# First product of each trip in the GpSimd stream of the Sturm-count eigenvalue loop

A Trainium2 kernel in raw Bass, reviewed for correctness before it was run.

## The reference

~~~python
import numpy as np
import jax
import jax.numpy as jnp
def _softmax(x, axis=-1):
    return jax.nn.softmax(x, axis=axis)
def _gelu(x):
    return jax.nn.gelu(x, approximate=True)
def _silu(x):
    return jax.nn.silu(x)
def _sigmoid(x):
    return jax.nn.sigmoid(x)
def _layernorm(x, axis=-1, eps=1e-05):
    m = jnp.mean(x, axis=axis, keepdims=True)
    v = jnp.var(x, axis=axis, keepdims=True)
    return (x - m) / jnp.sqrt(v + eps)
def _scatter_add(tgt, idx, src, axis=0):
    return tgt.at[idx].add(src)
def _segment_sum(src, seg, n):
    return jax.ops.segment_sum(src, seg, n)
kernel_name = 'mk_adj_preln_d4_adj_r2_a49517'
def setup_inputs(seed: int=0):
    np.random.seed(seed)
    _w = jnp.asarray
    def _rec_inputs():
        import jax
        import jax.numpy as jnp
        _gk = jax.random.key(seed)
        x = -0.0003929 + 0.9999 * jax.random.normal(jax.random.fold_in(_gk, 1), (8, 1024, 128), jnp.float32)
        _w = (1.0 + jnp.arange(1024, dtype=jnp.float32)) ** (-0.5)
        _w = _w / _w.mean()
        _pij = jnp.clip(0.0078125 * _w[:, None] * _w[None, :], 0.0, 1.0)
        _a = jax.random.uniform(jax.random.fold_in(_gk, 2), (1024, 1024)) < _pij
        _a = jnp.logical_or(_a, jnp.swapaxes(_a, -1, -2))
        _a = jnp.logical_or(_a, jnp.eye(1024, dtype=bool))
        _af = _a.astype(jnp.float32)
        _af = _af * jax.random.uniform(jax.random.fold_in(_gk, 3), (1024, 1024), jnp.float32, 0.05, 1)
        adj = _af
        return (x, adj)
    x, adj = _rec_inputs()
    def _L0_gnn_setup():
        import jax, jax.numpy as jnp
        import numpy as np
        EPS = 1e-05
        def _batchnorm(x, gamma, beta):
            mu = jnp.mean(x, axis=0)
            var = jnp.var(x, axis=0)
            return (x - mu) * jax.lax.rsqrt(var + EPS) * gamma + beta
        key = jax.random.key(seed)
        ks = jax.random.split(key, 4)
        b, n, d, h, o = (32, 1024, 128, 256, 128)
        features = jax.random.normal(ks[0], (b, n, d), dtype=jnp.float32)
        A = jax.random.uniform(ks[1], (n, n), dtype=jnp.float32)
        lim1 = float(np.sqrt(6.0 / (d + h)))
        W1 = jax.random.uniform(ks[2], (h, d), minval=-lim1, maxval=lim1, dtype=jnp.float32)
        b1 = jnp.zeros((h,), jnp.float32)
        lim2 = float(np.sqrt(6.0 / (h + o)))
        W2 = jax.random.uniform(ks[3], (o, h), minval=-lim2, maxval=lim2, dtype=jnp.float32)
        b2 = jnp.zeros((o,), jnp.float32)
        g1 = jnp.ones((h,), jnp.float32)
        be1 = jnp.zeros((h,), jnp.float32)
        g2 = jnp.ones((o,), jnp.float32)
        be2 = jnp.zeros((o,), jnp.float32)
        return {'features': features, 'A': A, 'W1': W1, 'b1': b1, 'g1': g1, 'be1': be1, 'W2': W2, 'b2': b2, 'g2': g2, 'be2': be2}
    _L0_gnn_all = _L0_gnn_setup()
    _L0_gnn_in = {k: v for k, v in _L0_gnn_all.items() if k in ('W1', 'b1', 'g1', 'be1', 'W2', 'b2', 'g2', 'be2')}
    del _L0_gnn_all
    def _L1_gnn_setup():
        import jax, jax.numpy as jnp
        import numpy as np
        B, N, C, D = (8, 1024, 128, 128)
        NEG = -1e+16
        key = jax.random.key(seed)
        k1, k2, k3, k4, k5 = jax.random.split(key, 5)
        inputs = jax.random.normal(k1, (B, N, C), dtype=jnp.float32)
        graph = jax.random.bernoulli(k2, 0.5, (N, N)).astype(jnp.float32)
        W = jax.random.normal(k3, (C, D), dtype=jnp.float32) * (1.0 / np.sqrt(C))
        b_lin = jax.random.normal(k4, (D,), dtype=jnp.float32) * 0.02
        b = jax.random.normal(k5, (D,), dtype=jnp.float32)
        return {'inputs': inputs, 'graph': graph, 'W': W, 'b_lin': b_lin, 'b': b}
    _L1_gnn_all = _L1_gnn_setup()
    _L1_gnn_in = {k: v for k, v in _L1_gnn_all.items() if k in ('W', 'b_lin', 'b')}
    del _L1_gnn_all
    def _L2_gnn_setup():
        import jax, jax.numpy as jnp
        import numpy as np
        B, N, D_IN, HID, D_OUT = (64, 512, 128, 128, 128)
        key = jax.random.key(seed)
        kf, ka, kw1, kw2 = jax.random.split(key, 4)
        features = jax.random.normal(kf, (B, N, D_IN), dtype=jnp.float32)
        A = jax.random.uniform(ka, (N, N), dtype=jnp.float32)
        A = 0.5 * (A + A.T)
        lim1 = float(np.sqrt(6.0 / (D_IN + HID)))
        lim2 = float(np.sqrt(6.0 / (HID + D_OUT)))
        W1 = jax.random.uniform(kw1, (D_IN, HID), minval=-lim1, maxval=lim1, dtype=jnp.float32)
        b1 = jnp.zeros((HID,), jnp.float32)
        W2 = jax.random.uniform(kw2, (HID, D_OUT), minval=-lim2, maxval=lim2, dtype=jnp.float32)
        b2 = jnp.zeros((D_OUT,), jnp.float32)
        return {'features': features, 'A': A, 'W1': W1, 'b1': b1, 'W2': W2, 'b2': b2}
    _L2_gnn_all = _L2_gnn_setup()
    _L2_gnn_in = {k: v for k, v in _L2_gnn_all.items() if k in ('W1', 'b1', 'W2', 'b2')}
    del _L2_gnn_all
    def _L3_gnn_setup():
        import jax, jax.numpy as jnp
        import numpy as np
        ALPHA = 0.2
        key = jax.random.key(seed)
        k1, k2, k3, k4 = jax.random.split(key, 4)
        B, N, Fin, Fout = (8, 1024, 128, 128)
        h = jax.random.normal(k1, (B, N, Fin), dtype=jnp.float32)
        adj = jax.random.randint(k2, (N, N), 0, 2).astype(jnp.float32)
        adj = jnp.maximum(adj, jnp.eye(N, dtype=jnp.float32))
        def xavier(k, shape, gain=1.414):
            fan_in, fan_out = (shape[0], shape[1])
            a = gain * np.sqrt(6.0 / (fan_in + fan_out))
            return jax.random.uniform(k, shape, dtype=jnp.float32, minval=-a, maxval=a)
        W = xavier(k3, (Fin, Fout))
        a = xavier(k4, (2 * Fout, 1))
        return {'h': h, 'adj_matrix': adj, 'W': W, 'a': a}
    _L3_gnn_all = _L3_gnn_setup()
    _L3_gnn_in = {k: v for k, v in _L3_gnn_all.items() if k in ('W', 'a')}
    del _L3_gnn_all
    return {'x': x, 'adj': adj, 'L0_gnn_W1': _L0_gnn_in['W1'], 'L0_gnn_b1': _L0_gnn_in['b1'], 'L0_gnn_g1': _L0_gnn_in['g1'], 'L0_gnn_be1': _L0_gnn_in['be1'], 'L0_gnn_W2': _L0_gnn_in['W2'], 'L0_gnn_b2': _L0_gnn_in['b2'], 'L0_gnn_g2': _L0_gnn_in['g2'], 'L0_gnn_be2': _L0_gnn_in['be2'], 'L1_gnn_W': _L1_gnn_in['W'], 'L1_gnn_b_lin': _L1_gnn_in['b_lin'], 'L1_gnn_b': _L1_gnn_in['b'], 'L2_gnn_W1': _L2_gnn_in['W1'], 'L2_gnn_b1': _L2_gnn_in['b1'], 'L2_gnn_W2': _L2_gnn_in['W2'], 'L2_gnn_b2': _L2_gnn_in['b2'], 'L3_gnn_W': _L3_gnn_in['W'], 'L3_gnn_a': _L3_gnn_in['a']}
def reference(x, adj, L0_gnn_W1, L0_gnn_b1, L0_gnn_g1, L0_gnn_be1, L0_gnn_W2, L0_gnn_b2, L0_gnn_g2, L0_gnn_be2, L1_gnn_W, L1_gnn_b_lin, L1_gnn_b, L2_gnn_W1, L2_gnn_b1, L2_gnn_W2, L2_gnn_b2, L3_gnn_W, L3_gnn_a):
    import jax
    import jax.numpy as jnp
    def _L0_gnn_ref(features, A, W1, b1, g1, be1, W2, b2, g2, be2):
        import jax, jax.numpy as jnp
        import numpy as np
        EPS = 1e-05
        def _batchnorm(x, gamma, beta):
            mu = jnp.mean(x, axis=0)
            var = jnp.var(x, axis=0)
            return (x - mu) * jax.lax.rsqrt(var + EPS) * gamma + beta
        b, n, d = features.shape
        A_norm = A + jnp.eye(n, dtype=A.dtype)
        deg = jnp.sum(A_norm, axis=0) + jnp.sum(A_norm, axis=1) - jnp.diagonal(A_norm)
        dinv = jax.lax.rsqrt(deg)
        A_hat = A_norm * dinv[:, None] * dinv[None, :]
        agg = jnp.einsum('nm,bmd->bnd', A_hat, features)
        x = agg.reshape(-1, d)
        h = jax.nn.relu(_batchnorm(x @ W1.T + b1, g1, be1))
        out = h @ W2.T + b2
        out = _batchnorm(out, g2, be2)
        return out.reshape(b, n, -1)
    def _L1_gnn_ref(inputs, graph, W, b_lin, b):
        import jax, jax.numpy as jnp
        import numpy as np
        B, N, C, D = (8, 1024, 128, 128)
        NEG = -1e+16
        h = jnp.einsum('bnc,cd->bnd', inputs, W) + b_lin
        scores = jnp.einsum('bnd,bmd->bnm', h, h) * graph[None, :, :]
        scores = jnp.where(scores == 0.0, NEG, scores)
        attention = jax.nn.softmax(scores, axis=2)
        return jnp.einsum('bnm,bmd->bnd', attention, h) + b
    def _L2_gnn_ref(features, A, W1, b1, W2, b2):
        import jax, jax.numpy as jnp
        import numpy as np
        B, N, D_IN, HID, D_OUT = (64, 512, 128, 128, 128)
        deg = jnp.sum(A, axis=0) + jnp.sum(A, axis=1) - jnp.diagonal(A)
        d_inv_sqrt = jnp.where(deg > 0, jax.lax.rsqrt(deg), 0.0)
        L = jnp.diag(deg) - A
        L_norm = d_inv_sqrt[:, None] * L * d_inv_sqrt[None, :]
        _, U = jnp.linalg.eigh(L_norm)
        agg = jnp.einsum('mn,bnd->bmd', U.T, features)
        h = jax.nn.relu(agg @ W1 + b1)
        out = h @ W2 + b2
        return jnp.einsum('nm,bmd->bnd', U, out)
    def _L3_gnn_ref(h, adj_matrix, W, a):
        import jax, jax.numpy as jnp
        import numpy as np
        ALPHA = 0.2
        Fout = W.shape[1]
        Wh = jnp.einsum('bnf,fo->bno', h, W)
        a1, a2 = (a[:Fout, 0], a[Fout:, 0])
        s1 = Wh @ a1
        s2 = Wh @ a2
        e = s1[:, :, None] + s2[:, None, :]
        e = jnp.where(e >= 0, e, ALPHA * e)
        e = jnp.where(adj_matrix[None] == 0, -jnp.inf, e)
        attention = jax.nn.softmax(e, axis=-1)
        h_prime = jnp.einsum('bij,bjo->bio', attention, Wh)
        return h_prime
    h = jnp.maximum(_layernorm(x, axis=-1), 0.0)
    x = x + _L0_gnn_ref(h, adj, L0_gnn_W1, L0_gnn_b1, L0_gnn_g1, L0_gnn_be1, L0_gnn_W2, L0_gnn_b2, L0_gnn_g2, L0_gnn_be2)
    h = jnp.maximum(_layernorm(x, axis=-1), 0.0)
    x = x + _L1_gnn_ref(h, adj, L1_gnn_W, L1_gnn_b_lin, L1_gnn_b)
    h = jnp.maximum(_layernorm(x, axis=-1), 0.0)
    x = x + _L2_gnn_ref(h, adj, L2_gnn_W1, L2_gnn_b1, L2_gnn_W2, L2_gnn_b2)
    h = jnp.maximum(_layernorm(x, axis=-1), 0.0)
    x = x + _L3_gnn_ref(h, adj, L3_gnn_W, L3_gnn_a)
    return x
_drawn_inputs = setup_inputs
def setup_inputs(seed=0):
    import zlib
    import numpy as np
    out = dict(_drawn_inputs(seed))
    spreads = {'L0_gnn_b1': (0.0, 0.8),
     'L0_gnn_g1': (1.0, 0.2),
     'L0_gnn_be1': (0.0, 0.1),
     'L0_gnn_b2': (0.0, 0.8),
     'L0_gnn_g2': (1.0, 0.2),
     'L0_gnn_be2': (0.0, 0.1),
     'L2_gnn_b1': (0.0, 0.1),
     'L2_gnn_b2': (0.0, 0.1)}
    factors = {'L1_gnn_b_lin': 4.829}
    for name, (base, spread) in spreads.items():
        noise = np.random.default_rng([zlib.crc32(name.encode()), seed]).standard_normal(out[name].shape)
        drawn = base * np.exp(spread * noise) if base else spread * noise
        out[name] = jnp.asarray(drawn.astype(out[name].dtype))
    for name, factor in factors.items():
        out[name] = (out[name] * factor).astype(out[name].dtype)
    return out
~~~

## The kernel before

This version passed the check below.

Parts that the change does not touch are left out, as marked.

~~~python
from contextlib import ExitStack, contextmanager
import concourse.bass as bass
from concourse import mybir
ALU = mybir.AluOpType
ACT = mybir.ActivationFunctionType
F32 = mybir.dt.float32
BF16 = mybir.dt.bfloat16
AX_X = mybir.AxisListType.X
P = 128
N = 1024
NT = N // P
RETIRED = []
@contextmanager
def semaphore(nc, name):
    handle = nc.alloc_semaphore(name=name)
    yield handle
    RETIRED.append(handle)
def recycle_semaphores(nc):
    nc.clear_and_free_semaphores(list(RETIRED))
    RETIRED.clear()
    nc.all_engine_barrier()
def load_adjacency(nc, S, adj, tag="0"):
    with semaphore(nc, "adj_loaded" + tag) as adj_loaded, nc.Block() as block:
# ... lines 24 to 29 left out
def build_constants(nc, S):
    with semaphore(nc, "filled") as filled, semaphore(nc, "selected") as selected, nc.Block() as block:
# ... lines 32 to 41 left out
def clear_reflectors(nc, S):
    with semaphore(nc, "v_cleared") as v_cleared, nc.Block() as block:
# ... lines 44 to 47 left out
def build_laplacian(nc, S, gcn=False):
    A, L, ident = S["adj"], S["L"], S["ident"]
    with ExitStack() as ctx:
        tag = "g" if gcn else "l"
        sem = lambda n: ctx.enter_context(semaphore(nc, tag + n))
        turned = [ctx.enter_context(nc.psum_tensor(f"{tag}lap_turned{k}", [P, 2, 512], F32)) for k in range(2)]
        drow = ctx.enter_context(nc.psum_tensor(tag + "lap_drow", [P, 2, 512], F32))
        st = ctx.enter_context(nc.sbuf_tensor(tag + "lap_stat", [P, 12, NT], F32))
        junk = ctx.enter_context(nc.sbuf_tensor(tag + "lap_junk", [P, N], F32))
        dg = ctx.enter_context(nc.sbuf_tensor(tag + "lap_diag", [P, NT, P], F32))
# ... lines 58 to 84 left out
        def _(dve):
# ... lines 86 to 116 left out
            for t in range(NT):
# ... lines 118 to 124 left out
                if gcn:
                    continue
                link(nc.vector.scalar_tensor_tensor(out=L[:, t, t * P:(t + 1) * P], in0=ident[:, :], scalar=dd[:, t:t + 1],
                                                    in1=L[:, t, t * P:(t + 1) * P], op0=ALU.mult, op1=ALU.add))
NB_P = 32
PADC = 5 * NB_P + 16
XC = N + 5 * NB_P + 1
def tridiagonalise(nc, S):
    A, V, ident, ones = S["L"], S["V"], S["ident"], S["ones"]
    dB, eB, hinv = S["dB"], S["eB"], S["hinv"]
    with ExitStack() as ctx:
        sem = lambda n: ctx.enter_context(semaphore(nc, "tri_" + n))
        sb = lambda n, s, d=F32: ctx.enter_context(nc.sbuf_tensor("tri_" + n, s, d))
        ps = lambda n, s: ctx.enter_context(nc.psum_tensor("tri_" + n, s, F32))
# ... lines 139 to 165 left out
        LP = P // NB_P
# ... lines 167 to 169 left out
        def chunks(b):
            T = NT - b
# ... lines 172 to 182 left out
        def _(pool):
# ... lines 184 to 192 left out
            for k, (b, it0, cnt, s0, s1) in enumerate(bodies):
                T = NT - b
# ... lines 195 to 212 left out
        def _(pe):
# ... lines 214 to 218 left out
            for k, (b, it0, cnt, s0, s1) in enumerate(bodies):
                T = NT - b
                with pe.Fori(0, cnt) as it:
# ... lines 222 to 259 left out
                    if k == last_body:
                        continue
                    pe.wait_ge(w_ready, s1 - s0)
                    for f in range(2):
# ... lines 264 to 274 left out
            S_ = bodies[last_body][4] - bodies[last_body][3]
# ... lines 276 to 284 left out
        def _(act):
            act.wait_ge(low_ready, 7)
            for k, (b, it0, cnt, s0, s1) in enumerate(bodies):
                T = NT - b
                with act.Fori(0, cnt) as it:
# ... lines 290 to 309 left out
                    W = s1 - s0
# ... lines 311 to 322 left out
        def _(dve):
            V_ = nc.vector
# ... lines 325 to 335 left out
            for k, (b, it0, cnt, s0, s1) in enumerate(bodies):
                T = NT - b
                act_t = slice(b, NT)
                with dve.Fori(0, cnt) as it:
# ... lines 340 to 349 left out
                    for s in range(s0, s1):
                        r = s - s0
                        X = xcol(b); H_ = Hw[:, s, 0:T]; z = zS[:, s, 0:T]
# ... lines 353 to 431 left out
                    if k == last_body:
                        continue
                    after(kk)
                    dve.wait_ge(x_ready, s1 - s0)
# ... lines 436 to 448 left out
            L_ = NB_P - 1
# ... lines 450 to 468 left out
EPS = 1e-5
NB = 8
D = 128
GR = NB * NT
def flat(ap):
    return ap.rearrange("p a c -> p (a c)")
def norm_relu(nc, S, tag):
    x, h = S["x"], S["h"]
    with ExitStack() as ctx:
        sem = lambda n: ctx.enter_context(semaphore(nc, f"ln{tag}_" + n))
        sb = lambda n, s: ctx.enter_context(nc.sbuf_tensor(f"ln{tag}_" + n, s, F32))
# ... lines 480 to 495 left out
        def _(dve):
            V = nc.vector
# ... lines 498 to 525 left out
def load_rows(nc, S, x):
    with semaphore(nc, "x_loaded") as x_loaded, nc.Block() as block:
# ... lines 528 to 532 left out
def store_rows(nc, S, out):
    with semaphore(nc, "out_stored") as out_stored, nc.Block() as block:
# ... lines 535 to 539 left out
def gcn_layer(nc, S, prm):
    x, h, aT = S["x"], S["h"], S["aT"]
    F2, CH, NC = 2, 512, 2 * NB
    with ExitStack() as ctx:
        sem = lambda n: ctx.enter_context(semaphore(nc, "gcn_" + n))
        sb = lambda n, s: ctx.enter_context(nc.sbuf_tensor("gcn_" + n, s, F32))
# ... lines 546 to 550 left out
        psA = [ctx.enter_context(nc.psum_tensor(f"gcn_psA{k}", [P, CH], F32)) for k in range(2)]
        psZ = [ctx.enter_context(nc.psum_tensor(f"gcn_psZ{k}", [P, CH], F32)) for k in range(4)]
        psT = [ctx.enter_context(nc.psum_tensor(f"gcn_psT{k}", [P, 4, P], F32)) for k in range(2)]
# ... lines 554 to 641 left out
        def _(dve):
            V = nc.vector
# ... lines 644 to 684 left out
def attention_layer(nc, S, prm, dot):
    x, h, adj, ident = S["x"], S["h"], S["adj"], S["ident"]
    tag = "dot_" if dot else "gat_"
    T = NT
    ALL = NB * T
    with ExitStack() as ctx:
        sem = lambda n: ctx.enter_context(semaphore(nc, tag + n))
        sb = lambda n, s: ctx.enter_context(nc.sbuf_tensor(tag + n, s, F32))
        ps = lambda n, s: ctx.enter_context(nc.psum_tensor(tag + n, s, F32))
# ... lines 694 to 705 left out
        PE_PARTS = {0: "turn h", 2: "g", 3: "gT", 5: "sums"}
        ACT_PARTS = {1: "hT", 4: "gT", 5: "s2"}
        DVE_PARTS = {2: "g", 5: "s1"}
# ... lines 709 to 721 left out
        def _(pe):
# ... lines 723 to 781 left out
            for G in range(ALL):
                if dot and G + 1 < ALL:
                    scores(G + 1)
                turn(G)
                if G:
                    weigh(G - 1)
                if G + T < ALL and G % T in PE_PARTS:
                    part(G // T + 1, PE_PARTS[G % T])
            weigh(ALL - 1)
        @block.scalar
        def _(act):
# ... lines 793 to 818 left out
            for G in range(ALL):
# ... lines 820 to 822 left out
                nc.scalar.activation(pr[:, G % 2, :], s[:, G % 2, :], ACT.Exp, bias=nm[:, G % T:G % T + 1], accum_out=sm[:, G % T:G % T + 1]).then_inc(ex_ready, 1)
                if not dot and G + 2 < ALL:
                    add(G + 2)
                for k in range(2):
                    act.wait_ge(p_turned, 2 * G + k + 1)
                    if k == 0 and G >= 2:
                        act.wait_ge(o_done, G - 1)
                    nc.scalar.activation(flat(pT[:, G % 2, 4 * k:4 * k + 4, :]), psP[k][:, :], ACT.Copy).then_inc(p_copied, 1)
                if G + T < ALL and G % T in ACT_PARTS:
                    part(G // T + 1, ACT_PARTS[G % T])
        @block.vector
        def _(dve):
            V = nc.vector
# ... lines 836 to 890 left out
            for G in range(ALL):
                process(G)
                if G >= 2:
                    collect(G - 2)
                if G + T < ALL and G % T in DVE_PARTS:
                    part(G // T + 1, DVE_PARTS[G % T])
            collect(ALL - 2)
            collect(ALL - 1)
            dve.wait_ge(o_added, ALL)
def spectral_layer(nc, S, prm):
    x, h, U, UT = S["x"], S["h"], S["U"], S["UT"]
    with ExitStack() as ctx:
        sem = lambda n: ctx.enter_context(semaphore(nc, "spec_" + n))
        sb = lambda n, s: ctx.enter_context(nc.sbuf_tensor("spec_" + n, s, F32))
        ps = lambda n, s: ctx.enter_context(nc.psum_tensor("spec_" + n, s, F32))
# ... lines 906 to 963 left out
        def _(dve):
            V = nc.vector
# ... lines 966 to 979 left out
def turn_matrix(nc, S, src, dst, tag):
    with ExitStack() as ctx:
        pst = [ctx.enter_context(nc.psum_tensor(f"{tag}_ps{k}", [P, 2, 512], F32)) for k in range(4)]
        done = ctx.enter_context(semaphore(nc, tag + "_done"))
        copied = [ctx.enter_context(semaphore(nc, tag + f"_copied{k}")) for k in range(2)]
# ... lines 985 to 1003 left out
def back_transform(nc, S):
    V_, U = S["V"], S["U"]
    with ExitStack() as ctx:
        sem = lambda n: ctx.enter_context(semaphore(nc, "bt_" + n))
        sb = lambda n, s: ctx.enter_context(nc.sbuf_tensor("bt_" + n, s, F32))
# ... lines 1009 to 1011 left out
        psG = [ctx.enter_context(nc.psum_tensor(f"bt_psG{k}", [P, 2, 512], F32)) for k in range(4)]
# ... lines 1013 to 1016 left out
        ROUNDS = 6
# ... lines 1018 to 1054 left out
                last.then_inc(c_done, 1)
                pe.wait_ge(c_copied, 2 * i + 2)
                pe.wait_ge(vt_copied, i + 1)
                for k, t in enumerate(range(b, NT)):
                    if k >= 2:
                        pe.wait_ge(u_sub, tiles_before(i) + k - 1)
                    for c in range(2):
                        last = nc.tensor.matmul(psG[2 + k % 2][:, c, :], vT[:, i % 2, t * P:(t + 1) * P], c2[:, c * 512:(c + 1) * 512], start=True, stop=True)
                    last.then_inc(u_done, 1)
        @block.gpsimd
        def _(pool):
            for b in range(NT):
                nc.gpsimd.tensor_copy(one[:, b, :], ident[:, :]).then_inc(sel, 1)
            pool.wait_ge(chain, 1)
            nc.gpsimd.affine_select(out=lowP[:, 0, :, :], in_=inv[:, 1, :, :], compare_op=ALU.is_gt, fill=0.0, base=0,
                                    pattern=[[0, NT], [-1, P]], channel_multiplier=1).then_inc(tri_ready, 1)
            nc.gpsimd.affine_select(out=upN[:, 0, :, :], in_=inv[:, 1, :, :], compare_op=ALU.is_gt, fill=0.0, base=0,
                                    pattern=[[0, NT], [1, P]], channel_multiplier=-1).then_inc(tri_ready, 1)
        @block.scalar
        def _(act):
            nc.scalar.activation(root[:, :], S["hinv"][:, :], ACT.Sqrt).then_inc(rooted, 1)
            for i, b in enumerate(reversed(range(NT))):
                act.wait_ge(vt_done, i + 1)
                nc.scalar.activation(vT[:, i % 2, b * P:N], flat(psG[0][:, :, :])[:, b * P:N], ACT.Copy).then_inc(vt_copied, 1)
        @block.vector
        def _(dve):
            V = nc.vector
            dve.wait_ge(rooted, 1)
            V.tensor_scalar(c1[:, :], root[:, :], 1e-30, None, ALU.max).then_inc(rooted, 1)
            dve.wait_ge(rooted, 2)
            V.reciprocal(c1[:, :], c1[:, :]).then_inc(rooted, 1)
            dve.wait_ge(rooted, 3)
            V.tensor_tensor(c1[:, :], c1[:, :], S["hinv"][:, :], ALU.mult).then_inc(rooted, 1)
            dve.wait_ge(rooted, 4)
            V.tensor_tensor(c1[:, :], c1[:, :], root[:, :], ALU.add).then_inc(rooted, 1)
            dve.wait_ge(rooted, 5)
            V.tensor_scalar(root[:, :], c1[:, :], 0.5, None, ALU.mult).then_inc(rooted, 1)
            dve.wait_ge(rooted, 6)
            V.tensor_tensor(V_[:, :, :], V_[:, :, :], root[:, :].unsqueeze(1).broadcast_to([P, NT, N]), ALU.mult).then_inc(scaled, 1)
            dve.wait_ge(gram_done, 1)
            V.tensor_copy(inv[:, 1, :, :], psG[0][:, :, :].rearrange("p a (c d) -> p (a c) d", d=P)).then_inc(chain, 1)
            dve.wait_ge(tri_ready, 2)
            dve.wait_ge(sel, NT)
            V.tensor_tensor(inv[:, 0, :, :], one[:, :, :], lowP[:, 0, :, :], ALU.subtract).then_inc(tri_ready, 1)
            v3 = lambda ps: ps[:, :, :].rearrange("p a (c d) -> p (a c) d", d=P)
            for r in range(ROUNDS):
                a = r % 2
                dve.wait_ge(mm, 2 * r + 1)
                V.tensor_copy(lowP[:, 1 - a, :, :], v3(psG[0])).then_inc(cp, 1)
                V.tensor_copy(upN[:, 1 - a, :, :], v3(psG[1])).then_inc(cp, 1)
                dve.wait_ge(mm, 2 * r + 2)
                V.tensor_copy(inv[:, 1 - a, :, :], v3(psG[2])).then_inc(cp, 1)
            n = 0
            for i, b in enumerate(reversed(range(NT))):
                dve.wait_ge(c_done, 2 * i + 1)
                V.tensor_copy(c1[:, :], flat(psG[1][:, :, :])).then_inc(c_copied, 1)
                dve.wait_ge(c_done, 2 * i + 2)
                V.tensor_copy(c2[:, :], flat(psG[1][:, :, :])).then_inc(c_copied, 1)
                for k, t in enumerate(range(b, NT)):
                    n += 1
                    dve.wait_ge(u_done, n)
                    V.tensor_tensor(U[:, t, :], U[:, t, :], flat(psG[2 + k % 2][:, :, :]), ALU.subtract).then_inc(u_sub, 1)
            dve.wait_ge(u_sub, n)
REFINE = 3
PTS = 7
GRP = 8
PACK = 8
KEEP = 1e-20
I32 = mybir.dt.int32
def eigenvalues(nc, S):
    dB, eB, nep, ne2p, lam, ident = S["dB"], S["eB"], S["nep"], S["ne2p"], S["lam"], S["ident"]
    HP = P // 2
    M = N // 2
    B = 2 * NT
    W = B * PTS
    HW = W // 2
    NG = M // GRP
    GRID = HP * W
    ROWS = 4
    FILLS = HP // ROWS
    NPASS = REFINE + 1
    with ExitStack() as ctx:
        sem = lambda n: ctx.enter_context(semaphore(nc, "ev_" + n))
        sb = lambda n, s, d=F32: ctx.enter_context(nc.sbuf_tensor("ev_" + n, s, d))
        a1 = sb("a1", [P, N + 1]); a2 = sb("a2", [P, N]); bd = sb("bound", [P, 4]); width = sb("width", [P, NPASS + 1])
        frac = sb("frac", [P, B, PTS]); grid = sb("grid", [P, W]); kth = sb("kth", [P, B]); kth8 = sb("kth8", [P, NT]); kbias = sb("kbias", [P, NT])
        x = sb("x", [P, B, PTS]); lo = sb("lo", [P, B]); base = sb("base", [P, 1])
        rowH = sb("rowH", [P, NG + 2, 2, GRP]); rowG = sb("rowG", [P, 2, 2, GRP]); shifted = sb("shifted", [P, 2, GRP, W]); past = sb("past", [P, GRP, W])
        seq = sb("seq", [P, 2, GRP + 2, W]); sgn = sb("sgn", [P, GRP + 1, W], BF16); same = sb("same", [P, GRP, W], BF16)
        u = sb("u", [P, W]); mx = sb("mx", [P, W]); um = sb("um", [P, W], BF16); none = sb("none", [P, GRP // 2 * W], BF16)
        Sg = sb("Sg", [P, W]); ge = sb("ge", [P, B, PTS]); nb = sb("nb", [P, B])
        swap = sb("swap", [P, P]); fold16 = sb("fold16", [P, P], BF16); top = sb("top", [P, 1]); bottom = sb("bottom", [P, 1])
        mid = sb("mid", [P, 4, W]); ms = sb("mid_sign", [P, 4, W])
        below = sb("below", [P, NT, FILLS]); idx = sb("idx", [P, NT]); idx2 = sb("idx2", [P, NT]); flat1 = sb("flat1", [P, ROWS * W]); junkV = sb("junkV", [P, ROWS * W]); junkA = sb("junkA", [P, ROWS * W])
        other = ctx.enter_context(nc.psum_tensor("ev_other", [P, 512], F32))[:, 0:2 * W].rearrange("p (s w) -> p s w", s=2)
        agree = ctx.enter_context(nc.psum_tensor("ev_agree", [P, 512], F32))[:, 0:GRP // 2 * W]
        turned = ctx.enter_context(nc.psum_tensor("ev_turned", [P, 512], F32))[:, 0:NT]
        pairs = [ctx.enter_context(nc.psum_tensor(f"ev_pairs{k}", [P, 512], F32)) for k in range(2)]
        spread = [ctx.enter_context(nc.psum_tensor(f"ev_spread{k}", [P, 512], F32))[:, 0:ROWS * W] for k in range(2)] + [bank[:, 0:ROWS * W] for bank in pairs]
        sums = [bank[:, 0:GRP // 2 * W] for bank in pairs]
        dummy = sb("dummy", [P, 2])
        setup, chain, tables, seq_ready, sgn_done, pass_ready, shifted_ready, summed, same_ready, opened, past_ready, ends_ready, swapped, middle_ready, signs_ready, halves_ready, folded, grid_ready, \
            spread_ready, evens, odds, idx_ready, idx_swapped, row_done = map(
                sem, ("setup", "chain", "tables", "seq_ready", "sgn_done", "pass_ready", "shifted_ready", "summed", "same_ready", "opened", "past_ready", "ends_ready", "swapped", "middle_ready", "signs_ready",
                      "halves_ready", "folded", "grid_ready", "spread_ready", "evens", "odds", "idx_ready", "idx_swapped", "row_done"))
        block = ctx.enter_context(nc.Block())
        xw = x[:, :, :].rearrange("p t m -> p (t m)")
        @block.gpsimd
        def _(pool):
            nc.gpsimd.iota(frac[:, :, :], pattern=[[0, B], [1, PTS]], base=1, channel_multiplier=0,
                           allow_small_or_imprecise_dtypes=True).then_inc(tables, 1)
            nc.gpsimd.iota(kth[:, :], pattern=[[P, B]], base=0, channel_multiplier=2,
                           allow_small_or_imprecise_dtypes=True).then_inc(tables, 1)
            nc.gpsimd.iota(kth8[:, :], pattern=[[2 * P, NT]], base=0, channel_multiplier=2,
                           allow_small_or_imprecise_dtypes=True).then_inc(tables, 1)
            nc.gpsimd.iota(grid[:, :], pattern=[[1, W]], base=1, channel_multiplier=W,
                           allow_small_or_imprecise_dtypes=True).then_inc(tables, 1)
            nc.gpsimd.memset(none[:, :], 0.0).then_inc(tables, 1)
            nc.gpsimd.memset(flat1[:, :], 1.0).then_inc(tables, 1)
            for q in range(NPASS):
                with pool.Fori(0, NG // PACK) as it:
                    pool.wait_ge(opened, it + (q * (NG // PACK) + 1))
                    for y in range(PACK):
                        for s in range(GRP):
                            at = y * (2 * GRP + 3) + 2 * (s - 1) if s else y * (2 * GRP + 3)
                            if at > 0:
                                pool.wait_ge(chain, at)
                            nc.gpsimd.tensor_scalar(past[:, s, :], seq[:, y % 2, s, :], rowG[:, y % 2, 1, s:s + 1], None, ALU.mult).then_inc(past_ready, 1)
        @block.scalar
        def _(act):
            nc.scalar.activation(dummy[:, 1:2], S["ones"][:, 0:1], ACT.Sign).then_inc(sgn_done, 1)
            def shift(z):
                for s in range(GRP):
                    last = nc.scalar.activation(shifted[:, z, s, :], xw, ACT.Identity, bias=rowG[:, z, 0, s:s + 1])
                last.then_inc(shifted_ready, 1)
            for q in range(NPASS):
                act.wait_ge(pass_ready, q + 1)
                for z in range(2):
                    shift(z)
                with act.Fori(0, NG // PACK) as it:
                    for y in range(PACK):
                        g = it * PACK + (q * NG + y)
                        act.wait_ge(seq_ready, g + 1)
                        nc.scalar.activation(sgn[:, :, :], seq[:, y % 2, 1:GRP + 2, :], ACT.Sign).then_inc(sgn_done, 1)
                        shift(y % 2)
                        act.wait_ge(summed, g + 1)
                        for h in range(2):
                            last = nc.scalar.activation(same[:, h * (GRP // 2):(h + 1) * (GRP // 2), :].rearrange("p s w -> p (s w)"), sums[h], ACT.Abs)
                        last.then_inc(same_ready, 1)
                act.wait_ge(middle_ready, q + 1)
                nc.scalar.activation(ms[:, :, :], mid[:, :, :], ACT.Sign).then_inc(signs_ready, 1)
                if q == 0:
                    act.wait_ge(grid_ready, 1)
                    for c in range(1, FILLS, 2):
                        act.wait_ge(spread_ready, c + 1)
                        for t in range(NT):
                            nc.scalar.activation(junkA[:, :], spread[c % 4], ACT.Sign, bias=kbias[:, t:t + 1], scale=-1.0, accum_out=below[:, t, c:c + 1]).then_inc(row_done, 1)
                            act.wait_ge(row_done, c // 2 * NT + t + 1)
                        nc.scalar.copy(dummy[:, 1:2], kbias[:, 0:1]).then_inc(odds, 1)
        @block.tensor
        def _(pe):
            pe.wait_ge(tables, 6)
            for q in range(NPASS):
                if q == 1:
                    pe.wait_ge(evens, FILLS // 2)
                    pe.wait_ge(odds, FILLS // 2)
                pe.wait_ge(sgn_done, q * NG + 2)
                nc.tensor.matmul(agree, fold16[:, :], none[:, :], start=True, stop=False, skip_group_check=True)
                with pe.Fori(0, NG // PACK) as it:
                    for y in range(PACK):
                        pe.wait_ge(sgn_done, it * PACK + (q * NG + y + 2))
                        for h in range(2):
                            for k in range(2):
                                last = nc.tensor.matmul(sums[h], S["ident16"][:, :], sgn[:, h * (GRP // 2) + k:(h + 1) * (GRP // 2) + k, :].rearrange("p s w -> p (s w)"),
                                                        start=(k == 0), stop=(k == 1))
                        last.then_inc(summed, 1)
                        pe.wait_ge(same_ready, it * PACK + (q * NG + y + 1))
                        for h in range(2):
                            nc.tensor.matmul(agree, fold16[:, :], same[:, h * (GRP // 2):(h + 1) * (GRP // 2), :].rearrange("p s w -> p (s w)"),
                                             start=False, stop=False, skip_group_check=True)
                pe.wait_ge(ends_ready, q + 1)
                nc.tensor.matmul(other, swap[:, :], seq[:, 0, 0:2, :], start=True, stop=True).then_inc(swapped, 1)
                pe.wait_ge(halves_ready, q + 1)
                nc.tensor.matmul(agree[:, 0:W], fold16[:, :], um[:, :], start=False, stop=True, skip_group_check=True).then_inc(folded, 1)
                if q == 0:
                    pe.wait_ge(grid_ready, 1)
                    for c in range(FILLS):
                        if c >= 4:
                            pe.wait_ge(odds if c % 2 else evens, (c - 4) // 2 + 1)
                        for r in range(ROWS):
                            i = c * ROWS + r
                            last = nc.tensor.matmul(spread[c % 4][:, r * W:(r + 1) * W], ident[:, i:i + 1].broadcast_to([P, P]), Sg[:, :], start=True, stop=True)
                        last.then_inc(spread_ready, 1)
                    pe.wait_ge(idx_ready, 1)
                    nc.tensor.matmul(turned, swap[:, :], idx[:, :], start=True, stop=True).then_inc(idx_swapped, 1)
        @block.vector
        def _(dve):
            n = [0]
            def link(ins):
                n[0] += 1
                ins.then_inc(setup, 1)
                dve.wait_ge(setup, n[0])
            V = nc.vector
            link(V.memset(nep[:, :], 0.0))
            link(V.tensor_scalar(nep[:, 1:N], eB[:, 0:N - 1], -1.0, None, ALU.mult))
            link(V.memset(ne2p[:, :], 0.0))
            link(V.scalar_tensor_tensor(out=ne2p[:, 1:N], in0=nep[:, 1:N], scalar=-1.0, in1=nep[:, 1:N], op0=ALU.mult, op1=ALU.mult))
            by_group = lambda a: a.rearrange("p (g s) -> p g s", s=GRP)
            link(V.memset(rowH[:, NG:NG + 2, :, :], 0.0))
            link(V.tensor_scalar(rowH[0:HP, 0:NG, 0, :], by_group(dB[0:HP, 0:M]), -1.0, None, ALU.mult))
            link(V.tensor_scalar(rowH[HP:P, NG - 1::-1, 0, ::-1], by_group(dB[HP:P, M:N]), -1.0, None, ALU.mult))
            link(V.tensor_copy(rowH[0:HP, 0:NG, 1, :], by_group(ne2p[0:HP, 0:M])))
            link(V.tensor_copy(rowH[HP:P, NG - 1::-1, 1, ::-1], by_group(ne2p[HP:P, M + 1:N + 1])))
            link(V.tensor_copy(swap[:, 0:HP], ident[:, HP:P]))
            link(V.tensor_copy(swap[:, HP:P], ident[:, 0:HP]))
            link(V.tensor_tensor(fold16[:, :], ident[:, :], swap[:, :], ALU.add))
            link(V.reduce_sum(top[:, :], ident[:, 0:HP], axis=AX_X))
            link(V.tensor_scalar(bottom[:, :], top[:, :], -1.0, None, ALU.add))
            link(V.scalar_tensor_tensor(out=a1[:, :], in0=nep[:, :], scalar=-1.0, in1=nep[:, :], op0=ALU.mult, op1=ALU.max))
            link(V.tensor_tensor(a2[:, :], a1[:, 0:N], a1[:, 1:N + 1], ALU.add))
            link(V.tensor_tensor(a1[:, 0:N], dB[:, :], a2[:, :], ALU.add))
            link(V.tensor_reduce(bd[:, 0:1], a1[:, 0:N], AX_X, ALU.max))
            link(V.tensor_tensor(a1[:, 0:N], dB[:, :], a2[:, :], ALU.subtract))
            link(V.tensor_reduce(bd[:, 1:2], a1[:, 0:N], AX_X, ALU.min))
            link(V.tensor_tensor(bd[:, 2:3], bd[:, 0:1], bd[:, 1:2], ALU.subtract))
            link(V.tensor_scalar(bd[:, 3:4], bd[:, 2:3], 1e-3, 1e-6, ALU.mult, ALU.add))
            link(V.tensor_tensor(base[:, :], bd[:, 1:2], bd[:, 3:4], ALU.subtract))
            link(V.scalar_tensor_tensor(out=width[:, 0:1], in0=bd[:, 3:4], scalar=2.0, in1=bd[:, 2:3], op0=ALU.mult, op1=ALU.add))
            dve.wait_ge(tables, 6)
            link(V.scalar_tensor_tensor(out=kth[:, :], in0=bottom[:, :].broadcast_to([P, B]), scalar=float(P), in1=kth[:, :],
                                        op0=ALU.mult, op1=ALU.add))
            link(V.scalar_tensor_tensor(out=grid[:, :], in0=bottom[:, :].broadcast_to([P, W]), scalar=float(GRID), in1=grid[:, :],
                                        op0=ALU.mult, op1=ALU.add))
            link(V.tensor_scalar(kbias[:, :], kth8[:, :], 0.5, None, ALU.add))
            for q in range(NPASS):
                if q == 0:
                    link(V.tensor_scalar(width[:, 1:2], width[:, 0:1], 1.0 / (GRID + 1), None, ALU.mult))
                    link(V.tensor_scalar(xw, grid[:, :], width[:, 1:2], base[:, :], ALU.mult, ALU.add))
                else:
                    link(V.tensor_scalar(width[:, q + 1:q + 2], width[:, q:q + 1], 1.0 / (PTS + 1), None, ALU.mult))
                    link(V.tensor_scalar(x[:, :, :], frac[:, :, :], width[:, q + 1:q + 2], None, ALU.mult))
                    link(V.tensor_tensor(x[:, :, :], x[:, :, :], lo[:, :].unsqueeze(2).broadcast_to([P, B, PTS]), ALU.add))
                link(V.memset(seq[:, 0, 0, :], 0.0))
                link(V.memset(seq[:, 0, 1, :], 1.0))
                V.tensor_copy(rowG[:, :, :, :], rowH[:, 0:2, :, :]).then_inc(pass_ready, 1)
                with dve.Fori(0, NG // PACK) as it:
                    k = 0
                    def mark(ins):
                        nonlocal k
                        k += 1
                        ins.then_inc(chain, 1)
# ... lines 1306 to 1310 left out
                    for y in range(PACK):
                        z = y % 2
                        for s in range(GRP):
                            if ready:
                                after(ready)
                            if s == 0:
                                dve.wait_ge(shifted_ready, it * PACK + (q * (NG + 2) + y + 1))
                            ku = mark(V.tensor_tensor(u[:, :], shifted[:, z, s, :], seq[:, z, s + 1, :], ALU.mult))
                            after(ku)
                            if s == 3:
                                dve.wait_ge(sgn_done, it * PACK + (q * NG + y + 1))
                            dve.wait_ge(past_ready, y * GRP + s + 1)
                            ready = mark(V.tensor_tensor(seq[:, z, s + 2, :], past[:, s, :], u[:, :], ALU.add))
                        after(ready)
                        kk = mark(V.tensor_reduce(mx[:, :], seq[:, z, GRP:GRP + 2, :].rearrange("p s w -> p w s"), AX_X, ALU.max, apply_absolute_value=True))
                        V.tensor_copy(rowG[:, z, :, :].unsqueeze(1), rowH[:, bass.ds(it * PACK + (y + 2), 1), :, :]).then_inc(seq_ready, 1)
                        after(kk)
                        kk = mark(V.tensor_scalar(mx[:, :].bitcast(I32), mx[:, :].bitcast(I32), 0x7F800000, 0x7F000000, ALU.bitwise_and, ALU.bitwise_xor))
                        after(kk)
                        ready = mark(V.tensor_tensor(seq[:, 1 - z, 0:2, :], seq[:, z, GRP:GRP + 2, :], mx[:, :].unsqueeze(1).broadcast_to([P, 2, W]), ALU.mult))
                    after(ready)
                    dve.sem_clear(range(chain.num, chain.num + 1))
                    dve.sem_clear(range(past_ready.num, past_ready.num + 1))
                V.memset(dummy[:, 0:1], 0.0).then_inc(ends_ready, 1)
                dve.wait_ge(swapped, q + 1)
                link(V.tensor_copy(mid[:, 0:2, :], other))
                link(V.tensor_copy(mid[:, 2, :], seq[:, 0, 1, :]))
                link(V.scalar_tensor_tensor(out=u[:, :], in0=mid[:, 0, :], scalar=ne2p[:, M:M + 1], in1=seq[:, 0, 0, :], op0=ALU.mult, op1=ALU.mult))
                link(V.tensor_tensor(mid[:, 3, :], mid[:, 1, :], mid[:, 2, :], ALU.mult))
                V.tensor_tensor(mid[:, 3, :], mid[:, 3, :], u[:, :], ALU.add).then_inc(middle_ready, 1)
# ... lines 1341 to 1347 left out
                if q:
# ... lines 1349 to 1351 left out
                    link(V.scalar_tensor_tensor(out=lo[:, :], in0=nb[:, :], scalar=width[:, q + 1:q + 2], in1=lo[:, :], op0=ALU.mult, op1=ALU.add))
                    continue
                total.then_inc(grid_ready, 1)
                for c in range(0, FILLS, 2):
# ... lines 1356 to 1375 left out
SEG = 16
SCALE = 4.0
NSEG = N // SEG
def eigenvectors(nc, S):
    dB, nep, ne2p, lam, lim, Y = S["dB"], S["nep"], S["ne2p"], S["lam"], S["lim"], S["Y"]
    J = NSEG
    TJ = NT * J
    with ExitStack() as ctx:
        sem = lambda n: ctx.enter_context(semaphore(nc, "vec_" + n))
        sb = lambda n, s, d=F32: ctx.enter_context(nc.sbuf_tensor("vec_" + n, s, d))
# ... lines 1386 to 1388 left out
        D_, E_, R_ = stj(Dm[:, :]), stj(Em[:, :]), stj(flat(Y[:, :, :]))
        rot = Em[:, 0:6 * TJ].rearrange("p (k f t j) -> p k f t j", f=2, t=NT, j=J)
        gA, gB0, gB1 = (Em[:, (6 + 2 * k) * TJ:(8 + 2 * k) * TJ].rearrange("p (f t j) -> p f t j", t=NT, j=J) for k in range(3))
        MF, MB = (Dm[:, 4 * k * TJ:4 * (k + 1) * TJ].rearrange("p (o i t j) -> p o i t j", i=2, t=NT, j=J) for k in range(2))
# ... lines 1393 to 1395 left out
        VF = sb("VF", [P, 2, NT, J]); VB = sb("VB", [P, 2, NT, J]); muF = sb("muF", [P, NT, J]); muB = sb("muB", [P, NT, J])
# ... lines 1397 to 1432 left out
        def _(dve):
# ... lines 1434 to 1442 left out
            V = nc.vector
# ... lines 1444 to 1482 left out
            POW = (0x7F800000, 0x7F000000, ALU.bitwise_and, ALU.bitwise_xor)
            bits = lambda a: a.bitcast(I32)
            aF, bF, aB, bB = VF[:, 0, :, :], VF[:, 1, :, :], VB[:, 0, :, :], VB[:, 1, :, :]
            for rnd in range(2):
# ... lines 1487 to 1520 left out
                for m in range(1, J):
                    at = (m - 1, J - m); to = (m, J - 1 - m)
                    for w, v, M_, p_, _, _ in ways:
                        after(k[w])
                        j = at[w]
                        k[w] = mark(V.tensor_tensor(p_[:, :, :, :], M_[:, :, :, :, j], v[:, :, :, j].unsqueeze(1).broadcast_to([P, 2, 2, NT]), ALU.mult))
                    for w, v, _, p_, _, _ in ways:
# ... lines 1528 to 1601 left out
                if rnd == 0:
# ... lines 1603 to 1625 left out
                    link(V.tensor_tensor(lam[:, :], lam[:, :], tr[:, :], ALU.add))
                    continue
                mark(V.tensor_tensor(D_, D_, tiles(wL), ALU.mult))
                k = mark(V.tensor_tensor(E_, E_, tiles(wR), ALU.mult))
# ... lines 1630 to 1692 left out
def program(nc, x, adj, prm, out):
    RETIRED.clear()
    with ExitStack() as ctx:
        sb = lambda n, s, d=F32: ctx.enter_context(nc.sbuf_tensor(n, s, d))
        mat = lambda n, k=N: nc.sbuf_tensor(n, [P, NT, k], F32)
        S = {"ident": sb("ident", [P, P]), "ident16": sb("ident16", [P, P], BF16), "ones": sb("ones", [P, P]), "deg": sb("deg", [P, NT]),
# ... lines 1699 to 1701 left out
        with mat("adj0") as a:
            S["adj"] = a
            load_adjacency(nc, S, adj)
            with mat("aT") as aT:
# ... lines 1706 to 1708 left out
                with nc.sbuf_tensor("h0", [P, GR, D], F32) as h:
# ... lines 1710 to 1712 left out
            with nc.sbuf_tensor("h1", [P, GR, D], F32) as h:
# ... lines 1714 to 1717 left out
        with ExitStack() as keep:
            kb = lambda n, s: keep.enter_context(nc.sbuf_tensor(n, s, F32))
            S["Y"] = UT = kb("UT", [P, NT, N])
            with ExitStack() as eig:
                eb = lambda n, s: eig.enter_context(nc.sbuf_tensor(n, s, F32))
# ... lines 1723 to 1734 left out
                with nc.sbuf_tensor("Dm", [P, NT * N], F32) as Dm, nc.sbuf_tensor("Em", [P, NT * N], F32) as Em:
# ... lines 1736 to 1744 left out
            with mat("U1") as U1:
                turn_matrix(nc, S, UT, U1, "uu")
                S["U"], S["UT"] = U1, UT
                with nc.sbuf_tensor("h2", [P, GR, D], F32) as h:
# ... lines 1749 to 1751 left out
        with mat("adj2") as a, nc.sbuf_tensor("h3", [P, GR, D], F32) as h:
# ... lines 1753 to 1757 left out
_INS = ['x', 'adj', 'L0_gnn_W1', 'L0_gnn_b1', 'L0_gnn_g1', 'L0_gnn_be1', 'L0_gnn_W2', 'L0_gnn_b2', 'L0_gnn_g2', 'L0_gnn_be2', 'L1_gnn_W', 'L1_gnn_b_lin', 'L1_gnn_b', 'L2_gnn_W1', 'L2_gnn_b1', 'L2_gnn_W2', 'L2_gnn_b2', 'L3_gnn_W', 'L3_gnn_a']
def kernel(**inputs):
# ... lines 1760 to 1765 left out
    for name in _INS:
        a = _np.ascontiguousarray(inputs[name])
        arrays[f"in_{name}_dram"] = a
        args[name] = nc.dram_tensor(f"in_{name}_dram", a.shape, _mybir.dt.from_np(a.dtype), kind="ExternalInput").ap()
    out = nc.dram_tensor("out_0_dram", (8, 1024, 128), F32, kind="ExternalOutput").ap()
# ... lines 1771 to 1774 left out
~~~

## The change

In the eigenvalue bisection, GpSimd forms the products `past[:, s, :]` (an older sequence term times a squared off-diagonal) while VectorE forms the other half of the recurrence. The change gives the opening step of each hardware-loop trip its own branch. There the per-partition factor is multiplied in as a broadcast tensor operand through `tensor_tensor`, without a wait on `chain`. All other steps keep `tensor_scalar` and their computed wait on `chain`.

~~~diff
--- before.py
+++ after.py
@@ -1176,9 +1176,12 @@
                     pool.wait_ge(opened, it + (q * (NG // PACK) + 1))
                     for y in range(PACK):
                         for s in range(GRP):
                             at = y * (2 * GRP + 3) + 2 * (s - 1) if s else y * (2 * GRP + 3)
-                            if at > 0:
+                            if y == 0 and s == 0:
+                                nc.gpsimd.tensor_tensor(past[:, s, :], seq[:, 0, 0, :], rowG[:, 0, 1, 0:1].broadcast_to([P, W]), ALU.mult).then_inc(past_ready, 1)
+                                continue
+                            if at:
                                 pool.wait_ge(chain, at)
                             nc.gpsimd.tensor_scalar(past[:, s, :], seq[:, y % 2, s, :], rowG[:, y % 2, 1, s:s + 1], None, ALU.mult).then_inc(past_ready, 1)
         @block.scalar
         def _(act):
~~~

## The check

The check is the build for the chip, then a run in the instruction-level simulator with its race detector on. The run must end, and the outputs must be finite and agree with the reference within bounds. The ways it can end:

A. it passes
B. a data race: two accesses to the same memory (SBUF, PSUM or DRAM) that nothing orders, a PSUM bank conflict among them
C. a semaphore race: a wait that different increments can meet, or an increment or clear that is not ordered with a wait and can change what the wait sees
D. deadlock or hang: instructions wait on each other for ever, whether the build finds the cycle, the simulator stops, or the run times out
E. NaN or inf turns up in an output or on the way
F. wrong values: finite, but they differ from the reference by more than the check allows
G. a read of memory that was never written or still holds another tile's data, or an access out of bounds
H. the build refuses the kernel: no space, an operand or instruction that the hardware rules do not allow, or a check of the builder such as low-precision accumulation
I. the chip stops the program with an error

## The review, before the run

**What differs.** Only `y == 0 and s == 0` is new. There `y % 2` is 0, so `seq[:, 0, 0, :]` and `rowG[:, 0, 1, 0:1]` are the bytes the old line read, and `past[:, 0, :]` is the same destination. `if at > 0` became `if at:`. The smallest `at` is 0, at y=0 with s=0 or s=1, and it is never negative, so the same waits are emitted.

**Increment counts.** A `continue` could have skipped the increment, but the new instruction carries `.then_inc(past_ready, 1)` before it. A trip still gives 8 × 8 = 64 increments. VectorE's largest wait is `y * GRP + s + 1` = 64, and only then does it clear `past_ready`. No increment is in flight at the clear.

**`chain`.** Each y makes 16 + 3 = 19 marks, which matches `2 * GRP + 3`, or 152 per trip. GpSimd's last wait is 7·19 + 12 = 145. VectorE clears `chain` only after the 64th `past_ready`, and that increment comes after this wait. GpSimd's next wait on `chain` lies behind `opened` of the following trip. None of this moved.

**`opened`.** GpSimd waits for `it + (q * 8 + 1)`, 32 values over four passes, as before. The VectorE line that raises it is not shown, but the change does not touch it.

**Read of `seq[:, 0, 0, :]`.** On the first trip of a pass, `link(V.memset(seq[:, 0, 0, :], 0.0))` has been waited for. On later trips, the last `ready` of y=7 is followed by `after(ready)` before the clears and before `opened`.

**Read of `rowG[:, 0, 1, 0:1]`.** This is the doubtful place. On later trips the row was copied at y=6 of the previous trip. At y=7, s=3 VectorE waits for `sgn_done`, which ScalarE raises only after that copy's `seq_ready`. The copy is therefore known complete before `opened`.

On a pass's first trip, the copy `V.tensor_copy(rowG[:, :, :, :], rowH[:, 0:2, :, :]).then_inc(pass_ready, 1)` has no visible VectorE wait before the loop. Order then rests on the hidden `opened` increment following it on the same engine. The old pointer scalar read these bytes at the same moment and passed. A new race would need a detector that ignores pointer scalars and an `opened` increment that does not imply completion.

**Overwriting `past[:, 0, :]`.** The earlier reader is VectorE's add at y=7, s=0. Its mark comes before the clears and before `opened`. The next writer, at y=1, s=0, waits for `chain` ≥ 19.

**GpSimd after GpSimd.** The Trainium skill's GPSIMD Engine Reference warns that consecutive instructions are not ordered between cores when one reads partitions another core wrote. The new product is elementwise with the same partitions in and out, so that hazard is absent.

**Legality.** All three operands are fp32 in SBUF and none is in PSUM. The skill's GPSIMD page describes `tensor_tensor` as an ordinary operation of this engine. `rowG[:, 0, 1, 0:1]` has shape [128, 1] and broadcasts to [128, 112], since W = 16·7. The same idiom feeds VectorE in `bottom[:, :].broadcast_to([P, W])`. Nothing shown uses a step-0 operand on GpSimd, so a small build risk remains.

**Port contention.** A GpSimd instruction that reads SBUF can block against VectorE instructions with two SBUF inputs. The Trainium skill's SBUF page describes a lock held for one instruction. That costs time but makes no cycle, because semaphore waits happen before the instruction starts.

**Numerics.** One fp32 multiply of the same two values gives the same product whether the factor arrives as a scalar or as a stream. No uninitialised bytes are added: `rowG` is filled at the start of every pass.

**Least trusted place:** the first-trip read of `rowG[:, 0, 1, 0:1]` behind `opened` alone, now a tensor operand.

Chances: A 92%, B 3%, C 0.5%, D 1%, E 0.3%, F 0.7%, G 0.3%, H 2%, I 0.2%.

Forecast: A.

## The result

The version passed the check. It also gave the right result on a Trainium2 chip.

## An earlier try

An earlier version of this change gave wrong values:

~~~text
output 0 (8, 1024, 128): relative error 2.550e-01 (under 2e-2 is asked for); farthest at (5, 774, 55): 2.2180895805358887 for 6.5308732986450195
~~~

From that version to this one:

~~~diff
--- before.py
+++ after.py
@@ -1171,22 +1171,23 @@
                            allow_small_or_imprecise_dtypes=True).then_inc(tables, 1)
             nc.gpsimd.memset(none[:, :], 0.0).then_inc(tables, 1)
             nc.gpsimd.memset(flat1[:, :], 1.0).then_inc(tables, 1)
             for q in range(NPASS):
                 with pool.Fori(0, NG // PACK) as it:
                     pool.wait_ge(opened, it + (q * (NG // PACK) + 1))
                     for y in range(PACK):
                         for s in range(GRP):
                             at = y * (2 * GRP + 3) + 2 * (s - 1) if s else y * (2 * GRP + 3)
-                            if at == 0:
+                            if y == 0 and s == 0:
                                 nc.gpsimd.tensor_tensor(past[:, s, :], seq[:, 0, 0, :], rowG[:, 0, 1, 0:1].broadcast_to([P, W]), ALU.mult).then_inc(past_ready, 1)
                                 continue
-                            pool.wait_ge(chain, at)
+                            if at:
+                                pool.wait_ge(chain, at)
                             nc.gpsimd.tensor_scalar(past[:, s, :], seq[:, y % 2, s, :], rowG[:, y % 2, 1, s:s + 1], None, ALU.mult).then_inc(past_ready, 1)
         @block.scalar
         def _(act):
             nc.scalar.activation(dummy[:, 1:2], S["ones"][:, 0:1], ACT.Sign).then_inc(sgn_done, 1)
             def shift(z):
                 for s in range(GRP):
                     last = nc.scalar.activation(shifted[:, z, s, :], xw, ACT.Identity, bias=rowG[:, z, 0, s:s + 1])
                 last.then_inc(shifted_ready, 1)
             for q in range(NPASS):
~~~

## Why

**The condition on the new branch.** The branch hard-codes step 0's operands, `seq[:, 0, 0, :]` and `rowG[:, 0, 1, 0:1]`, so it may serve only a step whose general operands are these. It also has no wait on `chain`, so it does not suit y=2, 4 or 6 with s=0, which have the same operands but a nonzero `at`. `if y == 0 and s == 0:` selects y=0, s=0 alone: `y % 2` is 0, `s` is 0, `at` is 0, and the destination is `past[:, 0, :]` either way.

**The slip that breaks it.** The earlier try selected the branch with `if at == 0:`. With `at = y * (2 * GRP + 3) + 2 * (s - 1) if s else y * (2 * GRP + 3)`, y=0, s=0 gives 0, and y=0, s=1 gives 2·(1−1) = 0 as well. No other pair gives 0.

Under that test the step y=0, s=1 also took the branch. It wrote `past[:, 1, :]` as `seq[:, 0, 0, :]` times factor 0, where the recurrence needs `seq[:, 0, 1, :]` times factor 1. In the first trip of a pass, `link(V.memset(seq[:, 0, 0, :], 0.0))` makes that wrong product zero, so one squared off-diagonal drops out of the recurrence. One of the 64 steps was wrong in each trip, over 8 trips and 4 passes.

Synchronisation was intact: each step still incremented `past_ready` once, and no step lost a needed wait. The result was therefore finite and wrong: "relative error 2.550e-01 (under 2e-2 is asked for)". The difference between the two versions is the test and the guard `if at:`, so these runs pin the failure to the step y=0, s=1.

**Why s=1 needs no wait at y=0.** It reads `seq[:, 0, 1, :]`. That row is set by `link(V.memset(seq[:, 0, 1, :], 1.0))`, or by the final rescale of y=7 in the trip before. VectorE has waited for either one before it goes on, through `link` or the closing `after(ready)`, and GpSimd enters each trip through its own wait on `opened`, whose increment is on a line left out. `if at:` leaves the wait out for this step and keeps the general `tensor_scalar`, as the version before did.

**Counts.** Each trip raises `past_ready` 64 times, and VectorE's largest wait is `y * GRP + s + 1` = 64. Had the `continue` skipped the increment, VectorE would have stopped at the latest at its wait for 8, at y=0, s=7: the eighth increment would then be that of y=1, s=0, which waits for `chain` ≥ 19, while VectorE would have made 15 marks. That variant was not run. `chain` gets 19 marks per y, and GpSimd's last wait is 7·19 + 12 = 145 of 152.

**Reads behind `opened`.** On later trips `rowG[:, 0, ...]` comes from the copy at y=6. At y=7, s=3 VectorE waits for `sgn_done` at `it * PACK + (q * NG + y + 1)`. ScalarE reaches that count only after the `seq_ready` of y=6, so the copy is complete.

On a pass's first trip the order of the `rowG` copy and the new read rests on where `opened` is raised. That line is left out. The pass with the race detector on is the evidence there, not a line that can be quoted.

**Not settled.** No run shows the eigenvalues themselves, so the path from the wrong product to the output is inferred. No timing is shown, so whether the broadcast form is faster or slower is unknown.

## On a chip

The version also gave the right result on a Trainium2 chip, so the GpSimd `tensor_tensor` with a broadcast operand works there on this input. That rests on the stated result; one right run does not prove the first-trip order of the `rowG` copy and the new read, which hangs on a line left out.

## The review in hindsight

The forecast was right. The deciding step was working out `at` with numbers: "The smallest `at` is 0, at y=0 with s=0 or s=1", together with the observation that only `y == 0 and s == 0` enters the new branch. That fact is what separates this version from the one that gave wrong values.

The review used the shared zero only to show that the waits are unchanged. It did not add that the fixed operands would be wrong for s=1, which is the reason the branch must test the indices. That is an omission, not an error. Its count of 64 increments and its check that the `continue` keeps the increment also hold. It named the first-trip read of `rowG` as least trusted; the runs showed no fault there.

## What to carry to other kernels

When a special case replaces computed indices with constants, list every loop index that meets its condition and compare the constants with the general operands for each. A semaphore threshold is a poor stand-in for an iteration: here s=0 and s=1 share the value 0, and testing it gave finite wrong values with all the waits and increments in order. When the special case ends in `continue`, check that it still raises the semaphore the other engine counts.
